# A change to a kernel

A Trainium2 kernel in raw Bass. Each change is traced through the code before it is run; then its result is given, and at the end why.

## The reference

~~~python
import numpy as np
import jax
import jax.numpy as jnp
def _softmax(x, axis=-1):
    return jax.nn.softmax(x, axis=axis)
def _gelu(x):
    return jax.nn.gelu(x, approximate=True)
def _silu(x):
    return jax.nn.silu(x)
def _sigmoid(x):
    return jax.nn.sigmoid(x)
def _layernorm(x, axis=-1, eps=1e-05):
    m = jnp.mean(x, axis=axis, keepdims=True)
    v = jnp.var(x, axis=axis, keepdims=True)
    return (x - m) / jnp.sqrt(v + eps)
def _scatter_add(tgt, idx, src, axis=0):
    return tgt.at[idx].add(src)
def _segment_sum(src, seg, n):
    return jax.ops.segment_sum(src, seg, n)
kernel_name = 'mk_macaron_d1_jaxref_r4_c47bcc'
def setup_inputs(seed: int=0):
    np.random.seed(seed)
    _w = jnp.asarray
    def _L0_attn_setup():
        import jax, jax.numpy as jnp
        import numpy as np
        BATCH, L, DM, N, R = (2, 512, 256, 16, 64)
        DT_MIN, DT_MAX = (0.001, 0.1)
        key = jax.random.key(seed)
        ks = jax.random.split(key, 6)
        x = jax.random.normal(ks[0], (BATCH, L, DM), jnp.float32)
        W_in = jax.random.normal(ks[1], (DM, 2 * N), jnp.float32) / np.sqrt(DM)
        b_in = jnp.zeros((2 * N,), jnp.float32)
        W_dt1 = jax.random.normal(ks[2], (DM, R), jnp.float32) / np.sqrt(DM)
        b_dt1 = jnp.zeros((R,), jnp.float32)
        dt_std = R ** (-0.5)
        W_dt2 = jax.random.uniform(ks[3], (R, DM), jnp.float32, minval=-dt_std, maxval=dt_std)
        u = jax.random.uniform(ks[4], (DM,), jnp.float32)
        dt0 = jnp.exp(u * (np.log(DT_MAX) - np.log(DT_MIN)) + np.log(DT_MIN))
        b_dt2 = dt0 + jnp.log(-jnp.expm1(-dt0))
        A_row = -(1.0 + jnp.arange(N, dtype=jnp.float32))
        A = jnp.tile(A_row[None, None, None, :], (1, 1, DM, 1))
        D = jnp.ones((DM,), jnp.float32)
        return {'x': x, 'W_in': W_in, 'b_in': b_in, 'W_dt1': W_dt1, 'b_dt1': b_dt1, 'W_dt2': W_dt2, 'b_dt2': b_dt2, 'A': A, 'D': D}
    _L0_attn_in = _L0_attn_setup()
    def _L0_ffn_setup():
        import jax, jax.numpy as jnp
        import numpy as np
        BLOCK_SIZE = 32
        FP6_E2M3_MAX = 7.5
        def _build_fp6_e2m3_grid():
            vals = set()
            for bits in range(64):
                s = bits >> 5 & 1
                e = bits >> 3 & 3
                m = bits & 7
                v = m / 8.0 if e == 0 else (1.0 + m / 8.0) * 2.0 ** (e - 1)
                vals.add(-v if s else v)
            return np.array(sorted(vals), dtype=np.float32)
        _GRID = jnp.asarray(_build_fp6_e2m3_grid())
        def _nearest_on_grid(x, grid):
            idx = jnp.clip(jnp.searchsorted(grid, x), 0, grid.shape[0] - 1)
            idx_lo = jnp.maximum(idx - 1, 0)
            v_hi = grid[idx]
            v_lo = grid[idx_lo]
            return jnp.where(jnp.abs(x - v_lo) <= jnp.abs(x - v_hi), v_lo, v_hi)
        def _mx_quantize(t, eps=1e-30):
            rows, K = t.shape
            blocks = t.reshape(rows, K // BLOCK_SIZE, BLOCK_SIZE)
            scales = jnp.maximum(jnp.max(jnp.abs(blocks), axis=-1) / FP6_E2M3_MAX, eps)
            q = _nearest_on_grid(blocks / scales[..., None], _GRID)
            return (q, scales)
        key = jax.random.key(seed)
        k1, k2, k3 = jax.random.split(key, 3)
        x = jax.random.normal(k1, (8, 2048, 256), dtype=jnp.float32)
        weight = jax.random.normal(k2, (256, 256), dtype=jnp.float32) * 0.02
        bias = jax.random.normal(k3, (256,), dtype=jnp.float32) * 0.02
        return {'x': x, 'weight': weight, 'bias': bias}
    _L0_ffn_in = _L0_ffn_setup()
    _d = {'L0_attn_x': _L0_attn_in['x'], 'L0_attn_W_in': _L0_attn_in['W_in'], 'L0_attn_b_in': _L0_attn_in['b_in'], 'L0_attn_W_dt1': _L0_attn_in['W_dt1'], 'L0_attn_b_dt1': _L0_attn_in['b_dt1'], 'L0_attn_W_dt2': _L0_attn_in['W_dt2'], 'L0_attn_b_dt2': _L0_attn_in['b_dt2'], 'L0_attn_A': _L0_attn_in['A'], 'L0_attn_D': _L0_attn_in['D'], 'L0_ffn_weight': _L0_ffn_in['weight'], 'L0_ffn_bias': _L0_ffn_in['bias']}
    _x0 = _d['L0_attn_x']
    _d['L0_attn_x'] = jax.random.normal(jax.random.fold_in(jax.random.key(seed), 1), (16, 512, 256), dtype=_x0.dtype)
    del _x0
    return _d
def reference(L0_attn_x, L0_attn_W_in, L0_attn_b_in, L0_attn_W_dt1, L0_attn_b_dt1, L0_attn_W_dt2, L0_attn_b_dt2, L0_attn_A, L0_attn_D, L0_ffn_weight, L0_ffn_bias):
    def _L0_attn_ref(x, W_in, b_in, W_dt1, b_dt1, W_dt2, b_dt2, A, D):
        import jax, jax.numpy as jnp
        import numpy as np
        BATCH, L, DM, N, R = (2, 512, 256, 16, 64)
        DT_MIN, DT_MAX = (0.001, 0.1)
        BC = x @ W_in + b_in
        Bm, Cm = (BC[..., :N], BC[..., N:])
        dt = jax.nn.softplus((x @ W_dt1 + b_dt1) @ W_dt2 + b_dt2)
        dt = jnp.clip(dt, 1e-07, 1000000.0)
        tmp = A * dt[..., None]
        A_bar = jnp.exp(tmp)
        B_barX = jnp.expm1(tmp) / tmp * dt[..., None] * Bm[:, :, None, :] * x[..., None]
        def combine(e1, e2):
            a1, b1 = e1
            a2, b2 = e2
            return (a1 * a2, a2 * b1 + b2)
        _, h = jax.lax.associative_scan(combine, (A_bar, B_barX), axis=1)
        return jnp.sum(h * Cm[:, :, None, :], axis=-1) + D * x
    def _L0_ffn_ref(x, weight, bias):
        import jax, jax.numpy as jnp
        import numpy as np
        BLOCK_SIZE = 32
        FP6_E2M3_MAX = 7.5
        def _build_fp6_e2m3_grid():
            vals = set()
            for bits in range(64):
                s = bits >> 5 & 1
                e = bits >> 3 & 3
                m = bits & 7
                v = m / 8.0 if e == 0 else (1.0 + m / 8.0) * 2.0 ** (e - 1)
                vals.add(-v if s else v)
            return np.array(sorted(vals), dtype=np.float32)
        _GRID = jnp.asarray(_build_fp6_e2m3_grid())
        def _nearest_on_grid(x, grid):
            idx = jnp.clip(jnp.searchsorted(grid, x), 0, grid.shape[0] - 1)
            idx_lo = jnp.maximum(idx - 1, 0)
            v_hi = grid[idx]
            v_lo = grid[idx_lo]
            return jnp.where(jnp.abs(x - v_lo) <= jnp.abs(x - v_hi), v_lo, v_hi)
        def _mx_quantize(t, eps=1e-30):
            rows, K = t.shape
            blocks = t.reshape(rows, K // BLOCK_SIZE, BLOCK_SIZE)
            scales = jnp.maximum(jnp.max(jnp.abs(blocks), axis=-1) / FP6_E2M3_MAX, eps)
            q = _nearest_on_grid(blocks / scales[..., None], _GRID)
            return (q, scales)
        batch_shape = x.shape[:-1]
        in_features = x.shape[-1]
        x2 = x.astype(jnp.float32).reshape(-1, in_features)
        w2 = weight.astype(jnp.float32)
        xq, xs = _mx_quantize(x2)
        wq, ws = _mx_quantize(w2)
        xd = (xq * xs[..., None]).reshape(x2.shape)
        wd = (wq * ws[..., None]).reshape(w2.shape)
        out = xd @ wd.T + bias
        return out.reshape(*batch_shape, -1)
    x = L0_attn_x
    x = x + 0.5 * _L0_ffn_ref(_layernorm(x, axis=-1), L0_ffn_weight, L0_ffn_bias)
    x = x + _L0_attn_ref(_layernorm(x, axis=-1), L0_attn_W_in, L0_attn_b_in, L0_attn_W_dt1, L0_attn_b_dt1, L0_attn_W_dt2, L0_attn_b_dt2, L0_attn_A, L0_attn_D)
    x = x + 0.5 * _L0_ffn_ref(_layernorm(x, axis=-1), L0_ffn_weight, L0_ffn_bias)
    return x
_drawn_inputs = setup_inputs
def setup_inputs(seed=0):
    import zlib
    import numpy as np
    out = dict(_drawn_inputs(seed))
    spreads = {'L0_attn_b_in': (0.0, 0.725), 'L0_attn_b_dt1': (0.0, 0.8), 'L0_attn_D': (1.0, 0.2)}
    factors = {'L0_ffn_bias': 3.801}
    for name, (base, spread) in spreads.items():
        noise = np.random.default_rng([zlib.crc32(name.encode()), seed]).standard_normal(out[name].shape)
        drawn = base * np.exp(spread * noise) if base else spread * noise
        out[name] = jnp.asarray(drawn.astype(out[name].dtype))
    for name, factor in factors.items():
        out[name] = (out[name] * factor).astype(out[name].dtype)
    return out
~~~

## The kernel

This version passes the check below. Parts that the changes do not touch are left out, as marked.

~~~python
import concourse.bass as bass
from concourse import mybir
from contextlib import ExitStack
BATCHES, SEQ, DM, NSTATE, RANK = 16, 512, 256, 16, 64
P = 128
TILES = SEQ // P
HALVES = DM // P
BLOCK = 32
BLOCKS = TILES * DM // BLOCK
CH = RANK + NSTATE
EPS = 1e-5
DEPTH = 4
LAG = 2
C_GROUP = 4
FP6_MAX = 7.5
CODE = 64.0
PRE_USES = ["f1_transpose0", "f1_transpose1", "f1_product0", "f1_product1",
            "z_transpose0", "z_transpose1", "project_ch", "project_b", "dt0", "dt1"]
POST_USES = ["y_transpose0", "y_transpose1", "f2_transpose0", "f2_transpose1", "f2_product0", "f2_product1"]
ALL_USES = POST_USES[0:2] + PRE_USES + POST_USES[2:6]
PROLOGUE, FIRST, MIDDLE, LAST, EPILOGUE = range(5)
def scratch_use(phase, b, use):
    if phase == PROLOGUE:
        start, at = 0, PRE_USES.index(use)
    elif phase == FIRST:
        start, at = len(PRE_USES), PRE_USES.index(use)
    else:
        start = 2 * len(PRE_USES) - len(ALL_USES) + b * len(ALL_USES)
        at = ALL_USES.index(use) if phase == MIDDLE else POST_USES.index(use)
        if phase == EPILOGUE:
            start += len(POST_USES)
    return at % 2, start // 2 + at // 2 if isinstance(start, int) else \
        b * (len(ALL_USES) // 2) + (len(PRE_USES) - len(ALL_USES) // 2 + at // 2)
def macaron_kernel(nc, x, W_in, b_in, W_dt1, b_dt1, W_dt2, b_dt2, A, D, W_ffn, b_ffn, out):
    f32, bf16, fp8 = mybir.dt.float32, mybir.dt.bfloat16, mybir.dt.float8e4
    ALU, ACT, AX = mybir.AluOpType, mybir.ActivationFunctionType, mybir.AxisListType
    with ExitStack() as ctx:
        def sb(name, shape, dt=f32):
            return ctx.enter_context(nc.sbuf_tensor(name, shape, dt))
        def bank(name):
            return ctx.enter_context(nc.psum_tensor(name, [P, 512], f32))
        def sem(name):
            return ctx.enter_context(nc.semaphore(name))
# ... lines 44 to 67 left out
        x_in = sb("x_in", [P, 2, TILES, DM])
        x_biased = sb("x_biased", [P, TILES, DM])
        x1 = sb("x1", [P, 2, TILES, DM])
        z = sb("z", [P, 2, TILES, DM])
        x2 = sb("x2", [P, TILES, DM])
# ... lines 73 to 96 left out
        norm1, norm_mix, norm2 = Norm("n1"), Norm("nm"), Norm("n2")
        quant1, quant2 = Quant("f1"), Quant("f2")
# ... lines 99 to 114 left out
        x_loaded = [sem("x_loaded0"), sem("x_loaded1")]
# ... lines 116 to 140 left out
        N_WEIGHTS = 16 * 14
        SETUP_BIAS = 1
        SETUP_W_SCALE = SETUP_BIAS + 3
        SETUP_W_CODE = SETUP_W_SCALE + 1
        SETUP_W_DEQ = SETUP_W_CODE + 1
        SETUP_DONE = SETUP_W_DEQ + 3
        c_rows = nc.dram_tensor("c_rows", (2, NSTATE, SEQ), f32, kind="Internal").ap()
        x_rows = x.rearrange("b (j p) c -> b p j c", p=P)
        out_rows = out.rearrange("b (j p) c -> b p j c", p=P)
        def turn(b, per, k):
            return b * per + k
        def loads_before(b, par):
            return b * 8 + (16 + 8 * par)
        def wait(engine, semaphore, value):
            if not isinstance(value, int) or value > 0:
                engine.wait_ge(semaphore, value)
        def cols(j):
            return slice(j * P, (j + 1) * P)
        def halfrows(t, h):
            return t[:, 2 * h:2 * h + 2, :]
        def spread_blocks(t, n):
            return t.unsqueeze(2).broadcast_to([P, n, BLOCK])
        def drive_program(engine, batch, slot_ahead, prepare, finish):
            prepare(0, 0)
            slot_ahead(0, 0, 0)
            batch(0, 0, FIRST)
            with engine.Fori(0, (BATCHES - 2) // 2) as i:
                batch(2 * i + 1, 1, MIDDLE)
                batch(2 * i + 2, 0, MIDDLE)
            batch(BATCHES - 1, 1, LAST)
            finish(BATCHES - 1, 1)
        block = ctx.enter_context(nc.Block())
        @block.sync
        def _(sp):
            for dst, src in [
                (w_rows[:, :, :], W_ffn.rearrange("(a p) k -> p a k", p=P)),
                (w_ch[:, :, 0:RANK], W_dt1.rearrange("(a p) n -> p a n", p=P)),
                (w_ch[:, :, RANK:CH], W_in[:, NSTATE:2 * NSTATE].rearrange("(a p) n -> p a n", p=P)),
# ... lines 179 to 188 left out
                (bias_raw[:, :], b_ffn.partition_broadcast(P)),
            ]:
                sp.dma_start(dst, src).then_inc(weights_in, 16)
            def load(c, par):
                sp.dma_start(x_in[:, par], x_rows[c]).then_inc(x_loaded[par], 16)
            def spread_c(b, par, g):
                if g:
                    wait(sp, products, turn(b, NSTATE, (g - 1) * C_GROUP))
                sp.dma_start(c_sb[:, g % 2], c_rows[par, g * C_GROUP:(g + 1) * C_GROUP, :]
                             .partition_broadcast(P)).then_inc(c_spread[g % 2], 16)
            def batch(b, par, phase):
                if phase != LAST:
                    load(b + 1, 1 - par)
                sp.wait_ge(abs_done, turn(b, 2, 1))
                wait(sp, products, turn(b, NSTATE, -C_GROUP))
                sp.dma_start(c_rows[par], ch_sb[RANK:CH, par, :]).then_inc(c_kept, 16)
                sp.wait_ge(c_kept, turn(b, 16, 16))
                for g in range(NSTATE // C_GROUP):
                    spread_c(b, par, g)
            load(0, 0)
            batch(0, 0, FIRST)
            with sp.Fori(0, (BATCHES - 2) // 2) as i:
                batch(2 * i + 1, 1, MIDDLE)
                batch(2 * i + 2, 0, MIDDLE)
            batch(BATCHES - 1, 1, LAST)
        @block.gpsimd
        def _(pool):
            nc.gpsimd.memset(ident[:, :], 0.0).then_inc(ident_done, 1)
# ... lines 217 to 220 left out
            nc.gpsimd.affine_select(out=ident[:, :], in_=ident[:, :], compare_op=ALU.not_equal, fill=1.0,
                                    base=0, pattern=[[-1, P]], channel_multiplier=1).then_inc(ident_done, 1)
            def newton(c, norm):
                v, y, t = norm.moments[:, :, 1], norm.root[:, 1, :], norm.newton
                pool.wait_ge(norm.root_done, turn(c, 2, 2))
# ... lines 226 to 235 left out
                nc.gpsimd.tensor_tensor(norm.rstd[:, :], t[:, 4], y, ALU.mult).then_inc(norm.rstd_steps, 1)
            def dequantise(c, q):
                pool.wait_ge(q.coded, turn(c, 1, 1))
                nc.gpsimd.tensor_tensor(pool_gate[:, :], eps[:, 0:1], eps[:, 0:1], ALU.add)
                nc.gpsimd.tensor_tensor(
                    q.rows[:, :, :].rearrange("p j (k e) -> p (j k) e", e=BLOCK),
                    q.code[:, :].rearrange("p (k e) -> p k e", e=BLOCK),
                    spread_blocks(q.scale[:, 1, :], BLOCKS), ALU.mult).then_inc(q.dequantised, 1)
            def bias_x(c, par, loads):
                pool.wait_ge(x_loaded[par], loads)
                wait(pool, norm_mix.stats_done, turn(c, 4, 0))
                nc.gpsimd.tensor_tensor(x_biased[:, :, :], x_in[:, par], bias_half[:, :].unsqueeze(1)
                                        .broadcast_to([P, TILES, DM]), ALU.add).then_inc(x_biased_done, 1)
            def bias_x2(c):
                pool.wait_ge(norm2.stats_done, turn(c, 4, 4))
                nc.gpsimd.tensor_tensor(x2_biased[:, :, :], x2[:, :, :], bias_half[:, :].unsqueeze(1)
                                        .broadcast_to([P, TILES, DM]), ALU.add).then_inc(x2_biased_done, 1)
            def softplus_sum(c, steps):
                if 0 in steps:
                    pool.wait_ge(round_done, turn(c, 1, 1))
                    nc.gpsimd.tensor_tensor(sp_sum[:, :, :], sp_exp[:, :, :], sp_sum[:, :, :],
                                            ALU.subtract).then_inc(soft_steps, 1)
                if 1 in steps:
                    pool.wait_ge(soft_steps, turn(c, 3, 1))
                    pool.wait_ge(ln_done, turn(c, 2, 2))
                    nc.gpsimd.tensor_tensor(sp_sum[:, :, :], sp_sum[:, :, :], sp_ln[:, :, :],
                                            ALU.add).then_inc(soft_steps, 1)
                if 2 in steps:
                    pool.wait_ge(soft_steps, turn(c, 3, 2))
                    nc.gpsimd.tensor_tensor(sp_sum[:, :, :], sp_sum[:, :, :], sp_relu[:, :, :],
                                            ALU.add).then_inc(soft_steps, 1)
# ... lines 267 to 271 left out
                nc.gpsimd.tensor_tensor(state[:, i], state[:, i], c_sb[:, g % 2, n % C_GROUP].unsqueeze(1)
                                        .broadcast_to([P, HALVES, SEQ]), ALU.mult).then_inc(products, 1)
            def batch(b, par, phase):
                pre, post = phase in (FIRST, MIDDLE), phase in (MIDDLE, LAST)
                for n in range(NSTATE):
                    product(b, n)
                    if pre and n == 0:
                        newton(b + 1, norm1)
                    if pre and n == 1:
                        bias_x(b + 1, 1 - par, loads_before(b, par))
                    if pre and n == 2:
                        dequantise(b + 1, quant1)
                    if post and n == 5:
                        newton(b - 1, norm2)
                    if pre and n == 6:
                        newton(b + 1, norm_mix)
                    if post and n == 8:
                        bias_x2(b - 1)
                    if post and n == 10:
                        dequantise(b - 1, quant2)
                    if pre and n in (12, 13):
                        softplus_sum(b + 1, (0,) if n == 12 else (1, 2))
            def prepare(c, par):
                pool.wait_ge(setup_dve, SETUP_BIAS)
                bias_x(c, par, 16)
                newton(c, norm1)
                dequantise(c, quant1)
                newton(c, norm_mix)
                softplus_sum(c, (0, 1, 2))
            def finish(c, par):
                bias_x2(c)
                newton(c, norm2)
                dequantise(c, quant2)
            drive_program(pool, batch, lambda b, par, n: None, prepare, finish)
        @block.scalar
        def _(act):
# ... lines 308 to 311 left out
            for h in range(HALVES):
                nc.scalar.activation(w_ffnT[:, h, :], scratch[0][:, h * DM:(h + 1) * DM], ACT.Copy,
                                     scale=0.5).then_inc(setup_act, 1)
            def root(c, norm):
                act.wait_ge(norm.moments_done, turn(c, 4, 4))
                nc.scalar.activation(norm.root[:, 0, :], norm.moments[:, :, 1], ACT.Ln,
                                     bias=eps[:, 0:1]).then_inc(norm.root_done, 1)
                act.wait_ge(norm.root_done, turn(c, 2, 1))
                nc.scalar.activation(norm.root[:, 1, :], norm.root[:, 0, :], ACT.Exp,
                                     scale=-0.5).then_inc(norm.root_done, 1)
            def drain(phase, b, use, dst):
                k, before = scratch_use(phase, b, use)
                act.wait_ge(scratch_filled[k], before + 1)
                nc.scalar.activation(dst, scratch[k][:, :], ACT.Copy).then_inc(scratch_drained[k], 1)
            def drain_ch(phase, b, par):
                k, before = scratch_use(phase, b, "project_ch")
                act.wait_ge(scratch_filled[k], before + 1)
                nc.scalar.activation(ch_sb[:, par], scratch[k][0:CH, :], ACT.Identity,
                                     bias=b_ch[:, 0:1]).then_inc(scratch_drained[k], 1)
# ... lines 331 to 341 left out
            def slot(b, par, n):
                i = n % DEPTH
                if n == 0:
                    act.wait_ge(norm_mix.normed, turn(b, 4, 4))
                wait(act, bz_transposed, turn(b, NSTATE, n + 1 - DEPTH))
                for j in range(TILES):
# ... lines 348 to 355 left out
            def store(phase, b, c, par):
# ... lines 357 to 359 left out
                act.dma_start(out_rows[c], x3[:, par]).then_inc(x3_free[par], 16)
            def copy_y(c):
                act.wait_ge(reduced, turn(c, NSTATE, NSTATE))
                for h in range(HALVES):
                    nc.scalar.activation(y_sb[:, h], y_acc[h][:, :], ACT.Copy).then_inc(y_copied, 1)
            def batch(b, par, phase):
                pre, post = phase in (FIRST, MIDDLE), phase in (MIDDLE, LAST)
                for n in range(NSTATE):
                    if n < NSTATE - 2:
                        slot(b, par, n + 2)
                    if pre and n == 0:
                        root(b + 1, norm1)
                    if post and n == 1:
                        copy_y(b - 1)
                    if pre and n == 4:
                        drain(phase, b, "f1_transpose0", quant1.deqT[:, 0])
                        drain(phase, b, "f1_transpose1", quant1.deqT[:, 1])
                    if post and n == 5:
                        root(b - 1, norm2)
                    if pre and n == 6:
                        root(b + 1, norm_mix)
                    if pre and n == 8:
                        drain(phase, b, "z_transpose0", zT[:, 1 - par, 0])
                        drain(phase, b, "z_transpose1", zT[:, 1 - par, 1])
                    if pre and n == 9:
                        drain_ch(phase, b, 1 - par)
                    if pre and n == 10:
                        softplus(phase, b, b + 1, 0)
                        softplus(phase, b, b + 1, 1)
                    if post and n == 12:
                        drain(phase, b, "f2_transpose0", quant2.deqT[:, 0])
                        drain(phase, b, "f2_transpose1", quant2.deqT[:, 1])
                if pre:
                    first_slots(b + 1, 1 - par)
                if post:
                    store(phase, b, b - 1, 1 - par)
# ... lines 396 to 398 left out
            def prepare(c, par):
                root(c, norm1)
                drain(PROLOGUE, c, "f1_transpose0", quant1.deqT[:, 0])
                drain(PROLOGUE, c, "f1_transpose1", quant1.deqT[:, 1])
                root(c, norm_mix)
                drain(PROLOGUE, c, "z_transpose0", zT[:, par, 0])
                drain(PROLOGUE, c, "z_transpose1", zT[:, par, 1])
                drain_ch(PROLOGUE, c, par)
                softplus(PROLOGUE, c, c, 0)
                softplus(PROLOGUE, c, c, 1)
            def finish(c, par):
                copy_y(c)
                root(c, norm2)
                drain(EPILOGUE, c, "f2_transpose0", quant2.deqT[:, 0])
                drain(EPILOGUE, c, "f2_transpose1", quant2.deqT[:, 1])
                store(EPILOGUE, c, c, par)
                for k in range(2):
                    act.wait_ge(x3_free[k], 16 + 16 * BATCHES // 2)
            drive_program(act, batch, lambda b, par, n: first_slots(b, par), prepare, finish)
        @block.vector
        def _(dve):
            def link(instruction, count):
                instruction.then_inc(setup_dve, 1)
                dve.wait_ge(setup_dve, count)
            def gate(semaphore, value):
                dve.wait_ge(semaphore, value)
                nc.vector.memset(dve_gate[:, :], 0.0)
            def scales(rows, scale, blocks, semaphore, base):
                nc.vector.tensor_reduce(scale[:, 0, :], rows.rearrange("p j (k e) -> p (j k) e", e=BLOCK), AX.X,
                                        ALU.max, apply_absolute_value=True).then_inc(semaphore, 1)
                dve.wait_ge(semaphore, base + 1)
                nc.vector.tensor_scalar(scale[:, 1, :], scale[:, 0, :], CODE / FP6_MAX, CODE * 1e-30,
                                        ALU.mult, ALU.max).then_inc(semaphore, 1)
                dve.wait_ge(semaphore, base + 2)
                nc.vector.reciprocal(scale[:, 2, :], scale[:, 1, :]).then_inc(semaphore, 1)
                gate(semaphore, base + 3)
# ... lines 435 to 455 left out
            def moments(c, rows, norm):
                for j in range(TILES):
                    nc.vector.bn_stats(norm.stats[:, j, :], rows[:, j, :]).then_inc(norm.stats_done, 1)
                gate(norm.stats_done, turn(c, 4, 4))
                for j in range(TILES):
                    nc.vector.bn_aggr(norm.moments[:, j, :], norm.stats[:, j, :]).then_inc(norm.moments_done, 1)
            def normalise(c, dst, rows, norm):
                dve.wait_ge(norm.rstd_steps, turn(c, 6, 6))
                for j in range(TILES):
                    nc.vector.tensor_scalar(dst[:, j, :], rows[:, j, :], norm.moments[:, j, 0:1],
                                            norm.rstd[:, j:j + 1], ALU.subtract, ALU.mult).then_inc(norm.normed, 1)
            def quantise_scales(c, q, norm):
                dve.wait_ge(norm.normed, turn(c, 4, 4))
                scales(q.rows[:, :, :], q.scale, BLOCKS, q.scale_steps, turn(c, 3, 0))
            def quantise_codes(q):
                encode(q.rows[:, :, :], q.code[:, :], q.scale, BLOCKS).then_inc(q.coded, 1)
# ... lines 472 to 480 left out
            def add_ffn1(phase, b, c, par):
                dve.wait_ge(x_biased_done, turn(c, 1, 1))
                for h in range(2):
                    drain_sum(phase, b, f"f1_product{h}", halfrows(x1[:, par], h), halfrows(x_biased, h))
                summed(phase, b, "f1_product")
            def add_mixer(phase, b, c, par):
                for h in range(2):
                    drain_sum(phase, b, f"y_transpose{h}", halfrows(x2, h), halfrows(x1[:, par], h))
                summed(phase, b, "y_transpose")
            def add_ffn2(phase, b, c, par, stores):
                dve.wait_ge(x2_biased_done, turn(c, 1, 1))
                dve.wait_ge(x3_free[par], stores)
                for h in range(2):
                    drain_sum(phase, b, f"f2_product{h}", halfrows(x3[:, par], h), halfrows(x2_biased, h))
            def take_b(phase, b, c, par):
                k, before = scratch_use(phase, b, "project_b")
                dve.wait_ge(scratch_filled[k], before + 1)
                nc.vector.tensor_tensor(b_rows[:, par], scratch[k][:, 0:TILES * NSTATE]
                                        .rearrange("p (j n) -> p j n", j=TILES),
                                        b_b[:, :].unsqueeze(1).broadcast_to([P, TILES, NSTATE]),
                                        ALU.add).then_inc(scratch_drained[k], 1)
            def softplus_round(c):
                dve.wait_ge(exp_done, turn(c, 2, 2))
                nc.vector.tensor_scalar(sp_sum[:, :, :], sp_exp[:, :, :], 1.0, -1.0, ALU.add,
                                        ALU.add).then_inc(round_done, 1)
            def clip_dt(c, par):
                dve.wait_ge(soft_steps, turn(c, 3, 3))
                nc.vector.tensor_scalar(dt_sb[:, par], sp_sum[:, :, :], 1e-7, 1e6, ALU.max, ALU.min).then_inc(dt_ready, 1)
            def slot(b, n):
                i, k = n % 2, n % DEPTH
                dve.wait_ge(bz_transposed, turn(b, NSTATE, n + 1))
                for h in range(HALVES):
                    dve.wait_ge(decay_ready, turn(b, 2 * NSTATE, 2 * n + h + 1))
                    nc.vector.scalar_tensor_tensor(drive[i][h][:, :], decay[:, k, h], -1.0, drive[i][h][:, :],
                                                   ALU.add, ALU.mult).then_inc(drive_ready, 1)
                wait(dve, reduced, turn(b, NSTATE, n + 1 - DEPTH))
                for h in range(HALVES):
                    dve.wait_ge(drive_ready, turn(b, 2 * NSTATE, 2 * n + h + 1))
                    nc.vector.tensor_tensor_scan(state[:, k, h], decay[:, k, h], drive[i][h][:, :], 0.0,
                                                 ALU.mult, ALU.add).then_inc(scanned, 1)
            def batch(b, par, phase):
                pre, post = phase in (FIRST, MIDDLE), phase in (MIDDLE, LAST)
                for n in range(NSTATE):
                    slot(b, n)
                    if pre and n == 0:
                        dve.wait_ge(x_loaded[1 - par], loads_before(b, par))
                        moments(b + 1, x_in[:, 1 - par], norm1)
                    if pre and n == 1:
                        normalise(b + 1, quant1.rows, x_in[:, 1 - par], norm1)
                        quantise_scales(b + 1, quant1, norm1)
                    if pre and n == 2:
                        quantise_codes(quant1)
                    if post and n == 4:
                        add_mixer(phase, b, b - 1, 1 - par)
                    if post and n == 5:
                        moments(b - 1, x2, norm2)
                    if pre and n == 6:
                        add_ffn1(phase, b, b + 1, 1 - par)
                        moments(b + 1, x1[:, 1 - par], norm_mix)
                    if pre and n == 7:
                        normalise(b + 1, z[:, 1 - par], x1[:, 1 - par], norm_mix)
                    if post and n == 8:
                        normalise(b - 1, quant2.rows, x2, norm2)
                    if post and n == 9:
                        quantise_scales(b - 1, quant2, norm2)
                    if post and n == 10:
                        quantise_codes(quant2)
                    if pre and n == 10:
                        take_b(phase, b, b + 1, 1 - par)
                    if pre and n == 12:
                        softplus_round(b + 1)
                    if pre and n == 14:
                        clip_dt(b + 1, 1 - par)
                    if post and n == 15:
                        add_ffn2(phase, b, b - 1, 1 - par, turn(b, 8, 8 * par))
            def prepare(c, par):
                dve.wait_ge(x_loaded[par], 16)
                moments(c, x_in[:, par], norm1)
                normalise(c, quant1.rows, x_in[:, par], norm1)
                quantise_scales(c, quant1, norm1)
                quantise_codes(quant1)
                add_ffn1(PROLOGUE, c, c, par)
                moments(c, x1[:, par], norm_mix)
                normalise(c, z[:, par], x1[:, par], norm_mix)
                take_b(PROLOGUE, c, c, par)
                softplus_round(c)
                clip_dt(c, par)
            def finish(c, par):
                add_mixer(EPILOGUE, c, c, par)
                moments(c, x2, norm2)
                normalise(c, quant2.rows, x2, norm2)
                quantise_scales(c, quant2, norm2)
                quantise_codes(quant2)
                add_ffn2(EPILOGUE, c, c, par, 16 + 8 * (c - par))
            drive_program(dve, batch, lambda b, par, n: None, prepare, finish)
        @block.tensor
        def _(pe):
# ... lines 578 to 583 left out
            pe.wait_ge(setup_act, HALVES)
            def take(phase, b, use):
                k, before = scratch_use(phase, b, use)
                wait(pe, scratch_drained[k], before)
                return k
            def after(phase, b, use):
                k, before = scratch_use(phase, b, use)
                pe.wait_ge(scratch_drained[k], before + 1)
            def transposes(phase, b, use, sources):
                k = take(phase, b, use)
                for j, source in enumerate(sources):
                    last = nc.tensor.transpose(scratch[k][:, cols(j)], source, ident[:, :])
                last.then_inc(scratch_filled[k], 1)
            def ffn_transposes(phase, b, c, which, q):
                pe.wait_ge(q.dequantised, turn(c, 1, 1))
                for h in range(HALVES):
                    transposes(phase, b, f"{which}_transpose{h}", [q.rows[:, j, cols(h)] for j in range(TILES)])
            def ffn_products(phase, b, which, q):
                for h in range(HALVES):
                    after(phase, b, f"{which}_transpose{h}")
                for pair in range(2):
                    k = take(phase, b, f"{which}_product{pair}")
                    for j in range(2):
                        for h in range(HALVES):
                            last = nc.tensor.matmul(scratch[k][:, j * DM:(j + 1) * DM], q.deqT[:, h, cols(2 * pair + j)],
                                                    w_ffnT[:, h, :], start=h == 0, stop=h == HALVES - 1)
                    last.then_inc(scratch_filled[k], 1)
            def z_transposes(phase, b, c, par):
                pe.wait_ge(norm_mix.normed, turn(c, 4, 4))
                for h in range(HALVES):
                    transposes(phase, b, f"z_transpose{h}", [z[:, par, j, cols(h)] for j in range(TILES)])
# ... lines 615 to 639 left out
            def slot(b, par, n):
                i, r = n % 2, n % DEPTH
                pe.wait_ge(bz_ready, turn(b, TILES * NSTATE, TILES * (n + 1)))
                wait(pe, scanned, turn(b, 2 * NSTATE, 2 * n - 2))
                for h in range(HALVES):
                    for j in range(TILES):
                        last = nc.tensor.transpose(drive[i][h][:, cols(j)], bz_rows[:, r, j, cols(h)], ident[:, :])
                last.then_inc(bz_transposed, 1)
# ... lines 648 to 656 left out
                                            start=False, stop=n == NSTATE - 1)
                last.then_inc(reduced, 1)
            def batch(b, par, phase):
                pre, post = phase in (FIRST, MIDDLE), phase in (MIDDLE, LAST)
                for n in range(NSTATE):
                    if n < NSTATE - 1:
                        slot(b, par, n + 1)
                    if n >= LAG:
                        reduce(b, par, n - LAG)
                    elif post:
                        reduce(b - 1, 1 - par, NSTATE - LAG + n)
                    if post and n == 3:
                        y_transposes(phase, b, b - 1)
                    if pre and n == 4:
                        ffn_transposes(phase, b, b + 1, "f1", quant1)
                    if pre and n == 5:
                        ffn_products(phase, b, "f1", quant1)
                    if pre and n == 8:
                        z_transposes(phase, b, b + 1, 1 - par)
                    if pre and n == 9:
                        project(phase, b, 1 - par)
                    if pre and n == 10:
                        project_dt(phase, b, 1 - par)
                    if post and n == 12:
                        ffn_transposes(phase, b, b - 1, "f2", quant2)
                    if post and n == 13:
                        ffn_products(phase, b, "f2", quant2)
                if pre:
                    slot(b + 1, 1 - par, 0)
            def prepare(c, par):
                ffn_transposes(PROLOGUE, c, c, "f1", quant1)
                ffn_products(PROLOGUE, c, "f1", quant1)
                z_transposes(PROLOGUE, c, c, par)
                project(PROLOGUE, c, par)
                project_dt(PROLOGUE, c, par)
            def finish(c, par):
                for n in range(NSTATE - LAG, NSTATE):
                    reduce(c, par, n)
                y_transposes(EPILOGUE, c, c)
                ffn_transposes(EPILOGUE, c, c, "f2", quant2)
                ffn_products(EPILOGUE, c, "f2", quant2)
            drive_program(pe, batch, slot, prepare, finish)
INPUTS = ["x", "W_in", "b_in", "W_dt1", "b_dt1", "W_dt2", "b_dt2", "A", "D", "weight", "bias"]
def kernel(**inputs):
# ... lines 701 to 705 left out
    for name in INPUTS:
# ... lines 707 to 709 left out
        args.append(nc.dram_tensor(name, a.shape, mybir.dt.from_np(a.dtype), kind="ExternalInput").ap())
    out = nc.dram_tensor("out", (BATCHES, SEQ, DM), mybir.dt.float32, kind="ExternalOutput").ap()
# ... lines 712 to 715 left out
~~~

## The check

Each version is built for the chip and then run in the instruction-level simulator with its race detector on. The run must end, and the outputs must be finite and agree with the reference within bounds. A version can fail by a data race, a semaphore race, a deadlock, NaN or inf, wrong values, a read of memory that it has not written, or a refusal by the build. The simulator fills memory that was never written with NaN and refuses most reads of bytes that still belong to an earlier tile.

## Change 1, to the kernel above

~~~diff
--- before.py
+++ after.py
@@ -17,8 +17,8 @@
 PRE_USES = ["f1_transpose0", "f1_transpose1", "f1_product0", "f1_product1",
             "z_transpose0", "z_transpose1", "project_ch", "project_b", "dt0", "dt1"]
 POST_USES = ["y_transpose0", "y_transpose1", "f2_transpose0", "f2_transpose1", "f2_product0", "f2_product1"]
-ALL_USES = POST_USES[0:2] + PRE_USES + POST_USES[2:6]
-PROLOGUE, FIRST, MIDDLE, LAST, EPILOGUE = range(5)
+ALL_USES = PRE_USES[0:2] + POST_USES[0:2] + PRE_USES[2:10] + POST_USES[2:6]
+PROLOGUE, FIRST, MIDDLE, BEFORE_LAST, LAST, EPILOGUE = range(6)
 def scratch_use(phase, b, use):
     if phase == PROLOGUE:
         start, at = 0, PRE_USES.index(use)
@@ -26,7 +26,7 @@
         start, at = len(PRE_USES), PRE_USES.index(use)
     else:
         start = 2 * len(PRE_USES) - len(ALL_USES) + b * len(ALL_USES)
-        at = ALL_USES.index(use) if phase == MIDDLE else POST_USES.index(use)
+        at = ALL_USES.index(use) if phase in (MIDDLE, BEFORE_LAST) else POST_USES.index(use)
         if phase == EPILOGUE:
             start += len(POST_USES)
     return at % 2, start // 2 + at // 2 if isinstance(start, int) else \
@@ -149,8 +149,8 @@
         out_rows = out.rearrange("b (j p) c -> b p j c", p=P)
         def turn(b, per, k):
             return b * per + k
-        def loads_before(b, par):
-            return b * 8 + (16 + 8 * par)
+        def loads_ahead(b, par):
+            return b * 8 + (32 - 8 * par)
         def wait(engine, semaphore, value):
             if not isinstance(value, int) or value > 0:
                 engine.wait_ge(semaphore, value)
@@ -160,18 +160,26 @@
             return t[:, 2 * h:2 * h + 2, :]
         def spread_blocks(t, n):
             return t.unsqueeze(2).broadcast_to([P, n, BLOCK])
+        def steps(phase):
+            return (phase in (FIRST, MIDDLE, BEFORE_LAST), phase in (MIDDLE, BEFORE_LAST, LAST),
+                    phase in (FIRST, MIDDLE))
         def drive_program(engine, batch, slot_ahead, prepare, finish):
             prepare(0, 0)
             slot_ahead(0, 0, 0)
             batch(0, 0, FIRST)
-            with engine.Fori(0, (BATCHES - 2) // 2) as i:
+            with engine.Fori(0, (BATCHES - 4) // 2) as i:
                 batch(2 * i + 1, 1, MIDDLE)
                 batch(2 * i + 2, 0, MIDDLE)
+            batch(BATCHES - 3, 1, MIDDLE)
+            batch(BATCHES - 2, 0, BEFORE_LAST)
             batch(BATCHES - 1, 1, LAST)
             finish(BATCHES - 1, 1)
         block = ctx.enter_context(nc.Block())
         @block.sync
         def _(sp):
+            def load(c, par):
+                sp.dma_start(x_in[:, par], x_rows[c]).then_inc(x_loaded[par], 16)
+            load(0, 0)
             for dst, src in [
                 (w_rows[:, :, :], W_ffn.rearrange("(a p) k -> p a k", p=P)),
                 (w_ch[:, :, 0:RANK], W_dt1.rearrange("(a p) n -> p a n", p=P)),
@@ -189,27 +197,27 @@
                 (bias_raw[:, :], b_ffn.partition_broadcast(P)),
             ]:
                 sp.dma_start(dst, src).then_inc(weights_in, 16)
-            def load(c, par):
-                sp.dma_start(x_in[:, par], x_rows[c]).then_inc(x_loaded[par], 16)
             def spread_c(b, par, g):
                 if g:
                     wait(sp, products, turn(b, NSTATE, (g - 1) * C_GROUP))
                 sp.dma_start(c_sb[:, g % 2], c_rows[par, g * C_GROUP:(g + 1) * C_GROUP, :]
                              .partition_broadcast(P)).then_inc(c_spread[g % 2], 16)
             def batch(b, par, phase):
-                if phase != LAST:
-                    load(b + 1, 1 - par)
                 sp.wait_ge(abs_done, turn(b, 2, 1))
+                if phase in (FIRST, MIDDLE):
+                    load(b + 2, par)
                 wait(sp, products, turn(b, NSTATE, -C_GROUP))
                 sp.dma_start(c_rows[par], ch_sb[RANK:CH, par, :]).then_inc(c_kept, 16)
                 sp.wait_ge(c_kept, turn(b, 16, 16))
                 for g in range(NSTATE // C_GROUP):
                     spread_c(b, par, g)
-            load(0, 0)
+            load(1, 1)
             batch(0, 0, FIRST)
-            with sp.Fori(0, (BATCHES - 2) // 2) as i:
+            with sp.Fori(0, (BATCHES - 4) // 2) as i:
                 batch(2 * i + 1, 1, MIDDLE)
                 batch(2 * i + 2, 0, MIDDLE)
+            batch(BATCHES - 3, 1, MIDDLE)
+            batch(BATCHES - 2, 0, BEFORE_LAST)
             batch(BATCHES - 1, 1, LAST)
         @block.gpsimd
         def _(pool):
@@ -250,17 +258,17 @@
                 pool.wait_ge(norm2.stats_done, turn(c, 4, 4))
                 nc.gpsimd.tensor_tensor(x2_biased[:, :, :], x2[:, :, :], bias_half[:, :].unsqueeze(1)
                                         .broadcast_to([P, TILES, DM]), ALU.add).then_inc(x2_biased_done, 1)
-            def softplus_sum(c, steps):
-                if 0 in steps:
+            def softplus_sum(c, step):
+                if step == 0:
                     pool.wait_ge(round_done, turn(c, 1, 1))
                     nc.gpsimd.tensor_tensor(sp_sum[:, :, :], sp_exp[:, :, :], sp_sum[:, :, :],
                                             ALU.subtract).then_inc(soft_steps, 1)
-                if 1 in steps:
+                if step == 1:
                     pool.wait_ge(soft_steps, turn(c, 3, 1))
                     pool.wait_ge(ln_done, turn(c, 2, 2))
                     nc.gpsimd.tensor_tensor(sp_sum[:, :, :], sp_sum[:, :, :], sp_ln[:, :, :],
                                             ALU.add).then_inc(soft_steps, 1)
-                if 2 in steps:
+                if step == 2:
                     pool.wait_ge(soft_steps, turn(c, 3, 2))
                     nc.gpsimd.tensor_tensor(sp_sum[:, :, :], sp_sum[:, :, :], sp_relu[:, :, :],
                                             ALU.add).then_inc(soft_steps, 1)
@@ -272,32 +280,36 @@
                 nc.gpsimd.tensor_tensor(state[:, i], state[:, i], c_sb[:, g % 2, n % C_GROUP].unsqueeze(1)
                                         .broadcast_to([P, HALVES, SEQ]), ALU.mult).then_inc(products, 1)
             def batch(b, par, phase):
-                pre, post = phase in (FIRST, MIDDLE), phase in (MIDDLE, LAST)
+                pre, post, ahead = steps(phase)
                 for n in range(NSTATE):
                     product(b, n)
-                    if pre and n == 0:
-                        newton(b + 1, norm1)
-                    if pre and n == 1:
-                        bias_x(b + 1, 1 - par, loads_before(b, par))
-                    if pre and n == 2:
-                        dequantise(b + 1, quant1)
+                    if pre and n == 4:
+                        newton(b + 1, norm_mix)
+                    if post and n == 4:
+                        bias_x2(b - 1)
                     if post and n == 5:
                         newton(b - 1, norm2)
-                    if pre and n == 6:
-                        newton(b + 1, norm_mix)
+                    if ahead and n == 7:
+                        bias_x(b + 2, par, loads_ahead(b, par))
                     if post and n == 8:
-                        bias_x2(b - 1)
-                    if post and n == 10:
                         dequantise(b - 1, quant2)
-                    if pre and n in (12, 13):
-                        softplus_sum(b + 1, (0,) if n == 12 else (1, 2))
+                    if pre and n in (10, 11, 12):
+                        softplus_sum(b + 1, n - 10)
+                    if ahead and n == 11:
+                        newton(b + 2, norm1)
+                    if ahead and n == 14:
+                        dequantise(b + 2, quant1)
             def prepare(c, par):
                 pool.wait_ge(setup_dve, SETUP_BIAS)
                 bias_x(c, par, 16)
                 newton(c, norm1)
                 dequantise(c, quant1)
                 newton(c, norm_mix)
-                softplus_sum(c, (0, 1, 2))
+                newton(c + 1, norm1)
+                bias_x(c + 1, 1 - par, 16)
+                dequantise(c + 1, quant1)
+                for step in range(3):
+                    softplus_sum(c, step)
             def finish(c, par):
                 bias_x2(c)
                 newton(c, norm2)
@@ -363,32 +375,31 @@
                 for h in range(HALVES):
                     nc.scalar.activation(y_sb[:, h], y_acc[h][:, :], ACT.Copy).then_inc(y_copied, 1)
             def batch(b, par, phase):
-                pre, post = phase in (FIRST, MIDDLE), phase in (MIDDLE, LAST)
+                pre, post, ahead = steps(phase)
                 for n in range(NSTATE):
                     if n < NSTATE - 2:
                         slot(b, par, n + 2)
-                    if pre and n == 0:
-                        root(b + 1, norm1)
-                    if post and n == 1:
-                        copy_y(b - 1)
-                    if pre and n == 4:
+                    if pre and n == 1:
                         drain(phase, b, "f1_transpose0", quant1.deqT[:, 0])
                         drain(phase, b, "f1_transpose1", quant1.deqT[:, 1])
-                    if post and n == 5:
+                    if post and n == 2:
+                        copy_y(b - 1)
+                    if pre and n == 5:
+                        root(b + 1, norm_mix)
+                    if post and n == 6:
                         root(b - 1, norm2)
-                    if pre and n == 6:
-                        root(b + 1, norm_mix)
-                    if pre and n == 8:
+                    if pre and n == 7:
                         drain(phase, b, "z_transpose0", zT[:, 1 - par, 0])
                         drain(phase, b, "z_transpose1", zT[:, 1 - par, 1])
-                    if pre and n == 9:
+                    if pre and n == 8:
                         drain_ch(phase, b, 1 - par)
-                    if pre and n == 10:
-                        softplus(phase, b, b + 1, 0)
-                        softplus(phase, b, b + 1, 1)
-                    if post and n == 12:
+                    if pre and n in (9, 10):
+                        softplus(phase, b, b + 1, n - 9)
+                    if post and n == 11:
                         drain(phase, b, "f2_transpose0", quant2.deqT[:, 0])
                         drain(phase, b, "f2_transpose1", quant2.deqT[:, 1])
+                    if ahead and n == 12:
+                        root(b + 2, norm1)
                 if pre:
                     first_slots(b + 1, 1 - par)
                 if post:
@@ -401,6 +412,7 @@
                 drain(PROLOGUE, c, "f1_transpose0", quant1.deqT[:, 0])
                 drain(PROLOGUE, c, "f1_transpose1", quant1.deqT[:, 1])
                 root(c, norm_mix)
+                root(c + 1, norm1)
                 drain(PROLOGUE, c, "z_transpose0", zT[:, par, 0])
                 drain(PROLOGUE, c, "z_transpose1", zT[:, par, 1])
                 drain_ch(PROLOGUE, c, par)
@@ -519,40 +531,41 @@
                     nc.vector.tensor_tensor_scan(state[:, k, h], decay[:, k, h], drive[i][h][:, :], 0.0,
                                                  ALU.mult, ALU.add).then_inc(scanned, 1)
             def batch(b, par, phase):
-                pre, post = phase in (FIRST, MIDDLE), phase in (MIDDLE, LAST)
+                pre, post, ahead = steps(phase)
                 for n in range(NSTATE):
                     slot(b, n)
-                    if pre and n == 0:
-                        dve.wait_ge(x_loaded[1 - par], loads_before(b, par))
-                        moments(b + 1, x_in[:, 1 - par], norm1)
-                    if pre and n == 1:
-                        normalise(b + 1, quant1.rows, x_in[:, 1 - par], norm1)
-                        quantise_scales(b + 1, quant1, norm1)
-                    if pre and n == 2:
-                        quantise_codes(quant1)
-                    if post and n == 4:
+                    if post and n == 2:
                         add_mixer(phase, b, b - 1, 1 - par)
-                    if post and n == 5:
-                        moments(b - 1, x2, norm2)
-                    if pre and n == 6:
+                    if pre and n == 3:
                         add_ffn1(phase, b, b + 1, 1 - par)
                         moments(b + 1, x1[:, 1 - par], norm_mix)
+                    if pre and n == 5:
+                        normalise(b + 1, z[:, 1 - par], x1[:, 1 - par], norm_mix)
+                    if post and n == 4:
+                        moments(b - 1, x2, norm2)
                     if pre and n == 7:
-                        normalise(b + 1, z[:, 1 - par], x1[:, 1 - par], norm_mix)
+                        take_b(phase, b, b + 1, 1 - par)
+                    if post and n == 6:
+                        normalise(b - 1, quant2.rows, x2, norm2)
+                    if post and n == 7:
+                        quantise_scales(b - 1, quant2, norm2)
                     if post and n == 8:
-                        normalise(b - 1, quant2.rows, x2, norm2)
-                    if post and n == 9:
-                        quantise_scales(b - 1, quant2, norm2)
-                    if post and n == 10:
                         quantise_codes(quant2)
                     if pre and n == 10:
-                        take_b(phase, b, b + 1, 1 - par)
-                    if pre and n == 12:
                         softplus_round(b + 1)
-                    if pre and n == 14:
+                    if ahead and n == 10:
+                        dve.wait_ge(x_loaded[par], loads_ahead(b, par))
+                        moments(b + 2, x_in[:, par], norm1)
+                    if post and n == 12:
+                        add_ffn2(phase, b, b - 1, 1 - par, turn(b, 8, 8 * par))
+                    if ahead and n == 12:
+                        normalise(b + 2, quant1.rows, x_in[:, par], norm1)
+                    if ahead and n == 13:
+                        quantise_scales(b + 2, quant1, norm1)
+                    if pre and n == 13:
                         clip_dt(b + 1, 1 - par)
-                    if post and n == 15:
-                        add_ffn2(phase, b, b - 1, 1 - par, turn(b, 8, 8 * par))
+                    if ahead and n == 14:
+                        quantise_codes(quant1)
             def prepare(c, par):
                 dve.wait_ge(x_loaded[par], 16)
                 moments(c, x_in[:, par], norm1)
@@ -562,7 +575,12 @@
                 add_ffn1(PROLOGUE, c, c, par)
                 moments(c, x1[:, par], norm_mix)
                 normalise(c, z[:, par], x1[:, par], norm_mix)
+                dve.wait_ge(x_loaded[1 - par], 16)
+                moments(c + 1, x_in[:, 1 - par], norm1)
                 take_b(PROLOGUE, c, c, par)
+                normalise(c + 1, quant1.rows, x_in[:, 1 - par], norm1)
+                quantise_scales(c + 1, quant1, norm1)
+                quantise_codes(quant1)
                 softplus_round(c)
                 clip_dt(c, par)
             def finish(c, par):
@@ -657,7 +675,7 @@
                                             start=False, stop=n == NSTATE - 1)
                 last.then_inc(reduced, 1)
             def batch(b, par, phase):
-                pre, post = phase in (FIRST, MIDDLE), phase in (MIDDLE, LAST)
+                pre, post, ahead = steps(phase)
                 for n in range(NSTATE):
                     if n < NSTATE - 1:
                         slot(b, par, n + 1)
@@ -665,21 +683,21 @@
                         reduce(b, par, n - LAG)
                     elif post:
                         reduce(b - 1, 1 - par, NSTATE - LAG + n)
-                    if post and n == 3:
+                    if pre and n == 0:
+                        ffn_transposes(phase, b, b + 1, "f1", quant1)
+                    if post and n == 2:
                         y_transposes(phase, b, b - 1)
-                    if pre and n == 4:
-                        ffn_transposes(phase, b, b + 1, "f1", quant1)
-                    if pre and n == 5:
+                    if pre and n == 3:
                         ffn_products(phase, b, "f1", quant1)
+                    if pre and n == 6:
+                        z_transposes(phase, b, b + 1, 1 - par)
+                    if pre and n == 7:
+                        project(phase, b, 1 - par)
                     if pre and n == 8:
-                        z_transposes(phase, b, b + 1, 1 - par)
-                    if pre and n == 9:
-                        project(phase, b, 1 - par)
-                    if pre and n == 10:
                         project_dt(phase, b, 1 - par)
-                    if post and n == 12:
+                    if post and n == 10:
                         ffn_transposes(phase, b, b - 1, "f2", quant2)
-                    if post and n == 13:
+                    if post and n == 11:
                         ffn_products(phase, b, "f2", quant2)
                 if pre:
                     slot(b + 1, 1 - par, 0)
~~~

### Trace

1. Hunks in order.
- ALL_USES puts f1_transpose0/1 ahead of y_transpose0/1. BEFORE_LAST is new, and scratch_use treats it as MIDDLE (scratch banks 0 and 1, scratch_filled, scratch_drained).
- loads_before becomes loads_ahead (x_loaded). steps(phase) yields pre, post, ahead.
- The Fori shrinks to 6 trips; batches 13 and 14 are peeled.
- SP issues load(0,0) first, load(1,1) before batch 0, and load(b+2, par) after abs_done.
- Pool: softplus_sum takes one step; norm1, bias_x and quant1 run two batches ahead; slots move.
- ACT: drains, roots and softplus move; root(b+2, norm1) lands at n=12.
- DVE: add_mixer at 2, add_ffn1 at 3, add_ffn2 at 12, and the norm1/quant1 chain for b+2 at 10 to 14.
- PE: f1 transposes at n=0, y at 2, products at 3, z/project/dt at 6 to 8, f2 at 10 and 11.
- The prologues also prepare c+1.

2. Is the scratch numbering consistent? PE issues f1_t, y, f1_p, z, ch/b, dt, f2_t, f2_p, which is exactly ALL_USES. Prologue and FIRST use 10 each; b=1 MIDDLE starts at 4+16=20. The register form gives 8b+2+at//2, and 8+2=10 per bank agrees. Batch 14 (BEFORE_LAST) starts at 228, LAST at 244, EPILOGUE at 250. 228+16=244 and 244+6=250. It holds, and every start is even, so the bank is at%2.

3. Batch coverage: FIRST 0; trips i=0..5 give 1..12; then 13, 14, 15. ahead covers b=0..13, so c=2..15, and the prologue covers c=0 and 1. pre covers 0..14. No batch is skipped or doubled.

4. Do the load counts match? load(0,0) and load(1,1) bring each x_loaded to 16. loads_ahead(0,0)=32, (1,1)=8+32-8=32, (2,0)=48, (13,1)=104+24=128. x_loaded[1] receives c=1,3,..,15, eight loads, 128. They match.

5. Can load(b+2, par) overwrite x_in[par] while x(b) is read? SP first runs `sp.wait_ge(abs_done, turn(b, 2, 1))`. The softplus of b follows dt0, project, z and norm_mix.normed, hence add_ffn1(b), which waits for `x_biased_done`; Pool's read is over. The norm1 read ended at `dve.wait_ge(norm.normed, turn(c, 4, 4))`. The same chain puts both waits for the older x_loaded value before the new increment. Closed. The earlier kernel also issued both first loads with no wait on setup.

6. x_biased: bias_x(b+2) at Pool n=7 waits `norm_mix.stats_done` at 4(b+2), that is the stats of b+1, issued at DVE n=3 after add_ffn1(b+1) and summed (summed is left out). The count x_biased_done of b+2 needed by add_ffn1(b+1) was produced one batch earlier. In the prologue, bias_x(1) waits 4, after add_ffn1(0).

7. quant1.rows: DVE n=12 of batch b writes rows for b+2. PE read rows(b+1) at n=0; ACT drained at n=1, PE multiplied at n=3, and add_ffn1 on DVE n=3 waited for that product. Ordered. Pool's dequantise(b+2) at n=14 waits coded, and PE reads after `q.dequantised` b+3 in the next batch. quant1.deqT is rewritten after a later f1 fill, which PE issues behind the older products, already drained.

8. x1, z, x2: x1[1-par] holds b-1 until add_mixer reads it at n=2; add_ffn1(b+1) overwrites at n=3 after the PE product, whose banks required y's drains. z[1-par] is overwritten at n=5; ACT's last read of z(b-1) fed bz_ready, then bz_transposed, which DVE waited on in batch b. x2 for b-1 at n=2 follows bias_x2(b-2), since add_ffn2(b-2) waited `x2_biased_done`. x2_biased is rewritten only after norm2 stats, behind add_ffn2(b-2) through the scratch chain. All close.

9. Deadlock, n=0 to 3 of a middle batch. PE n=0 needs dequantised(b+1), done last batch, and f2 drains from DVE n=12 of last batch. PE n=0 and 1 reduce the tail of b-1. ACT n=1 drains f1_t; ACT n=2 runs slot(4), needing bz_transposed of slot 0, then copy_y. PE n=2 runs reduce(b,0), which may wait on y_copied (left out); ACT reaches copy_y without it. y then fills, DVE n=2 drains, and PE n=3 takes the banks. DVE slot 3 needs reduced 16b, from PE n=1. No cycle.

10. n=3 to 8: add_ffn1 on DVE n=3 needs PE n=3, whose slot(4) needs scanned 6, from DVE n=2. Moments feed ACT n=5 root, then Pool n=4 newton, then DVE n=5 normalise, then PE n=6 z. norm2: DVE 4, ACT 6, Pool 5, DVE 6. take_b on DVE n=7 needs PE n=7: slot(8) wants scanned 14, from DVE n=6; reduce(5) wants product 5, before Pool's newton at 5; project wants ACT n=7, whose slot(9) wants bz_transposed of slot 5. Nothing points back.

11. n=8 to 15: ACT 9 and 10 follow PE n=8. softplus_round at DVE 10 frees Pool 10. PE n=10 needs dt drains (ACT 9, 10) and Pool 8, which needs DVE 8 codes. DVE 12 needs PE 11 (slot 12: scanned 22, from DVE 10) and ACT 11. DVE 12 normalise needs Pool 11, ACT 12, DVE 10. Pool 11's second step needs ln_done, from softplus. clip at 13 needs Pool 12, whose product(12) needs slot 12. Codes at 14 free Pool 14. No cycle.

12. Prologue: DVE runs moments(1) before take_b, and ACT runs root(1) before the z drains, so take_b's chain PE z, ACT drain, PE project stands behind work already issued. Pool newton(1) follows root(1); normalise(1) follows newton(1); dequantise(1) waits for codes that DVE issues before softplus_round. It ends.

13. Semaphore question: `after(phase, b, "f1_transpose{h}")` at PE n=3 waits scratch_drained before+1, yet DVE's y drain now raises the same semaphore past it. Could y's increment meet that wait in place of ACT's? y's fill went through `wait(pe, scratch_drained[k], before)` with before one higher than f1's, so PE had seen ACT's increment already. The increments have one order: ACT drain, PE fill, DVE drain. The wait is met on arrival and orders nothing false. How the detector views a wait passed by an unordered later increment is not printed, though SP's `products` waits have that form with one incrementing engine.

14. x3: add_ffn2 at n=12 keeps `turn(b, 8, 8 * par)`: 16 at b=1 and b=2, 32 at b=3, after the store in batch 1. store's waits are left out; its scratch number comes from the same function, and the next increment of that bank's drained count is ACT's own f1 drain after the store (or y, behind ACT's copy_y, in LAST).

15. No new buffer, operand kind or tile is added; no Pool instruction gains a PSUM operand, which the Trainium skill's PSUM page forbids. The name steps no longer clashes, since softplus_sum's argument is step.

16. Weighing: no fault was found. The riskiest new access is the prefetch into x_in[par], closed by `sp.wait_ge(abs_done, turn(b, 2, 1))`; next is the stale wait of step 13, closed by take for y. The forecast is that the version passes, with residual risk in the detector's view of step 13 and in left-out waits.

Verdict before the run: it passes the check (chance of passing: 80 in 100).

### Result

The version passed the check.

## Why change 1 passed

A near version gave wrong values:

~~~text
output 0 (16, 512, 256): relative error 6.504e-01 (under 2e-2 is asked for); farthest at (3, 304, 178): 3.0170748233795166 for -5.046594619750977
~~~

From that version to this one (the hunks that bear on the fault; 4 others are left out):

~~~diff
--- before.py
+++ after.py
@@ -18,5 +18,5 @@
             "z_transpose0", "z_transpose1", "project_ch", "project_b", "dt0", "dt1"]
 POST_USES = ["y_transpose0", "y_transpose1", "f2_transpose0", "f2_transpose1", "f2_product0", "f2_product1"]
-ALL_USES = PRE_USES[0:4] + POST_USES[0:2] + PRE_USES[4:10] + POST_USES[2:6]
+ALL_USES = PRE_USES[0:2] + POST_USES[0:2] + PRE_USES[2:10] + POST_USES[2:6]
 PROLOGUE, FIRST, MIDDLE, BEFORE_LAST, LAST, EPILOGUE = range(6)
 def scratch_use(phase, b, use):
@@ -535,14 +535,14 @@
                 for n in range(NSTATE):
                     slot(b, n)
-                    if pre and n == 2:
+                    if post and n == 2:
+                        add_mixer(phase, b, b - 1, 1 - par)
+                    if pre and n == 3:
                         add_ffn1(phase, b, b + 1, 1 - par)
                         moments(b + 1, x1[:, 1 - par], norm_mix)
-                    if post and n == 3:
-                        add_mixer(phase, b, b - 1, 1 - par)
-                    if pre and n == 4:
+                    if pre and n == 5:
                         normalise(b + 1, z[:, 1 - par], x1[:, 1 - par], norm_mix)
                     if post and n == 4:
                         moments(b - 1, x2, norm2)
-                    if pre and n == 6:
+                    if pre and n == 7:
                         take_b(phase, b, b + 1, 1 - par)
                     if post and n == 6:
@@ -686,13 +686,13 @@
                     if pre and n == 0:
                         ffn_transposes(phase, b, b + 1, "f1", quant1)
-                    if pre and n == 2:
+                    if post and n == 2:
+                        y_transposes(phase, b, b - 1)
+                    if pre and n == 3:
                         ffn_products(phase, b, "f1", quant1)
-                    if post and n == 3:
-                        y_transposes(phase, b, b - 1)
-                    if pre and n == 5:
+                    if pre and n == 6:
                         z_transposes(phase, b, b + 1, 1 - par)
-                    if pre and n == 6:
+                    if pre and n == 7:
                         project(phase, b, 1 - par)
-                    if pre and n == 7:
+                    if pre and n == 8:
                         project_dt(phase, b, 1 - par)
                     if post and n == 10:
~~~

The place that could most easily break is `x1[:, 1 - par]`. It has two halves, so batches b-1 and b+1 share one. `add_mixer(phase, b, b - 1, 1 - par)` reads b-1 there, and `add_ffn1(phase, b, b + 1, 1 - par)` overwrites it.

This version puts the mixer at `if post and n == 2:` and the sum at `if pre and n == 3:`. `ALL_USES = PRE_USES[0:2] + POST_USES[0:2] + PRE_USES[2:10] + POST_USES[2:6]` gives both pairs the same order, y at 2 and 3, f1 products at 4 and 5. PE's `wait(pe, scratch_drained[k], before)` therefore holds each product until y has left that bank.

The near version had `add_ffn1` at 2 and `add_mixer` at 3, with PE and ALL_USES reordered to match. Its banks and counts stayed consistent, so nothing raced or hung, but the mixer added y of b-1 to x1 of b+1.

By that code the wrong outputs are batches 0 to 13. The reported (3, 304, 178) fits: in batch 4, x1 of batch 5 stood where x1 of batch 3 was needed. The rule, read before the half is reused, comes from the code. The message names only the error and its farthest place; the other moved lines likely play no part.

On a chip. No chip run of this version is shown, and a pass in the simulator leaves that open.

The trace in hindsight. The forecast was right. Step 8 decided it: "x1[1-par] holds b-1 until add_mixer reads it at n=2; add_ffn1(b+1) overwrites at n=3". That is exactly the order which the near version reversed. Step 2 supports it with the matching scratch order.

Recounted and correct are starts 20, 228, 244 and 250, load waits 32, 32, 48 and 128, `scanned` 6, 14 and 22, and the `x3_free` values 16, 16 and 32.

Step 16 named the `x_in` prefetch as riskiest, while the near run shows x1 was the tighter place. The pass settles step 13's doubt about the detector. Steps 8, 9, 13 and 14 lean on left-out `drain_sum`, `reduce` and `store`; steps 5 and 11 lean on `softplus`, whose lines are left out, and step 11 also on the left-out waits of `product`.

To carry over. When stages of different batches are reordered on one engine, check for every two-half buffer that the last read of batch b-1 still precedes the write of batch b+1. Matching semaphore and bank counts do not show this.
